# A change to a kernel

A Trainium2 kernel in raw Bass. Each change is traced through the code before it is run; then its result is given, and at the end why.

## The inputs

From the reference program:

~~~python
kernel_name = 'mk_seq_postln_d2_jaxref_r8_15b184'
~~~

The reference program's inputs, by name, type and shape:

~~~text
L0_attn_x: float32 [4, 1024, 128]
L0_attn_Wqkv: float32 [384, 128]
L0_attn_Wout: float32 [128, 128]
L0_ffn_Wg: float32 [8, 128]
L0_ffn_W1: float32 [8, 256, 128]
L0_ffn_W2: float32 [8, 256, 128]
L0_ffn_W3: float32 [8, 128, 256]
L1_attn_w_qkv: float32 [384, 128]
L1_attn_w_out: float32 [128, 128]
L1_attn_b_out: float32 [128]
L1_ffn_rW1: float32 [128, 256]
L1_ffn_rb1: float32 [256]
L1_ffn_rW2: float32 [256, 4]
L1_ffn_rb2: float32 [4]
L1_ffn_We1: float32 [4, 128, 512]
L1_ffn_be1: float32 [4, 512]
L1_ffn_We2: float32 [4, 512, 128]
L1_ffn_be2: float32 [4, 128]
~~~

## The kernel

This version passes the check below. Parts that the changes do not touch are left out, as marked.

~~~python
from contextlib import ExitStack
import numpy as np
import concourse.bass as bass
from concourse import mybir
ALU = mybir.AluOpType
ACT = mybir.ActivationFunctionType
AXX = mybir.AxisListType.X
F32 = mybir.dt.float32
F32R = mybir.dt.float32r
U32 = mybir.dt.uint32
P = 128
B, T, D, H = 4, 1024, 128, 16
DK = D // H
NTOK = B * T
CH = 512
TPC = CH // P
CPB = T // CH
KT = T // P
NT = NTOK // P
HG = 4
G = H // HG
NG = B * G
SLOT = 32
E0, F0 = 8, 256
E1, F1 = 4, 512
NH = E0 * F0 // P
assert NH == E1 * F1 // P
SCALE = float(DK) ** -0.5
CLIP = 10.0
EPS = 1e-5
NS = 2
NP = 4
AHEAD = 3
VW = P + SLOT
LO = 16
def steps_of(causal):
    out = []
    for qc in range(CPB):
        for kt in range(KT if not causal else (qc + 1) * TPC):
            for hp in range(HG // 2):
                q0 = max(qc * CH, kt * P) if causal else qc * CH
                out.append([qc, kt, hp, q0, (qc + 1) * CH - q0, False])
        out[-1][5] = True
    return out
class Layer:
    def __init__(self, n, sem):
        self.n = n
        self.causal = n == 0
        self.steps = steps_of(self.causal)
        self.S = len(self.steps)
        assert self.S % NP == 0 and self.S % NS == 0
        self.last = [s for s, x in enumerate(self.steps) if x[5]]
        self.k_rows = 4 * DK if self.causal else 3 * DK + 2
        self.hi_on = ["dve" if self.causal and s % 4 == 1 else "act" for s in range(self.S)]
        self.lo_on = ["pool" if (s % 4 == 3 if self.causal else s % 2 == 1) else "dve" for s in range(self.S)]
        self.norm_prev, self.norm_0 = 2, self.last[0] + 3
        self.max_from = 2
        self.turn = [] if self.causal else [24, 25]
        self.jobs0 = 1 + len(self.turn)
        self.jobs = 2 + len(self.turn)
        self.max_jobs = 0 if self.causal else KT * HG * 2
        self.v_used = [max(s for s, x in enumerate(self.steps) if x[1] == kt) for kt in range(KT)]
        self.stacks_loaded = [sem(f"l{n}_stacks_loaded{p}") for p in range(2)]
        self.v_staged = sem(f"l{n}_v_staged")
        self.scores_ready = sem(f"l{n}_scores_ready")
        self.exp_done = sem(f"l{n}_exp_done")
        self.act_hi = sem(f"l{n}_act_hi")
        self.dve_hi = sem(f"l{n}_dve_hi") if self.causal else None
        self.dve_lo = sem(f"l{n}_dve_lo")
        self.pool_lo = sem(f"l{n}_pool_lo")
        self.pv_done = sem(f"l{n}_pv_done")
        self.o_free = sem(f"l{n}_o_free")
        self.o_saved = sem(f"l{n}_o_saved")
        self.spare_ready = sem(f"l{n}_spare_ready")
        self.spare_free = sem(f"l{n}_spare_free")
        self.chain = sem(f"l{n}_chain")
        self.normed = sem(f"l{n}_normed")
        if self.causal:
            self.clip_done = sem(f"l{n}_clip_done")
        else:
# ... lines 81 to 84 left out
    def spare_base(self, i):
        return self.jobs0 + len(self.turn) + self.jobs * (i - 1)
    def max_jobs_at(self, s):
        if self.causal or s < self.max_from:
            return range(0)
        k = s - self.max_from
        return range(min(3 * k, self.max_jobs), min(3 * (k + 1), self.max_jobs))
    def count(self, on, who, i, s):
        return i * on.count(who) + on[:s + 1].count(who)
    def around(self, i, s, prev, nxt):
        if s < 0:
            return (i - 1, s + self.S) if prev else None
        if s >= self.S:
            return (i + 1, s - self.S) if nxt else None
        return i, s
class Chain:
    def __init__(self, eng, sem):
        self.eng, self.sem, self.base, self.n = eng, sem, 0, 0
    def at(self, base):
        self.base, self.n = base, 0
    def link(self, ins, apart=None):
        self.n += 1
        ins.then_inc(self.sem, 1)
        self.eng.wait_ge(self.sem, self.base + self.n)
        if apart is not None:
            self.eng.sem_inc(apart, 1)
def build_program(nc, d, out):
    with ExitStack() as ctx:
        def sb(name, shape, dt=F32):
            return ctx.enter_context(nc.sbuf_tensor(name, shape, dt))
        def sem(name):
            return ctx.enter_context(nc.semaphore(name))
        bank = [ctx.enter_context(nc.psum_tensor(f"bank{i}", [P, CH], F32)) for i in range(4)]
        score = [ctx.enter_context(nc.psum_tensor(f"score{i}", [P, 2, CH], F32)) for i in range(NS)]
        hbank = [score[0][:, 0, :], score[0][:, 1, :], score[1][:, 0, :], score[1][:, 1, :]]
        ident = sb("ident", [P, P])
        tri = sb("tri", [P, P])
# ... lines 122 to 126 left out
        b_o1 = sb("b_o1", [P, D])
        wg = sb("wg", [P, E0])
        w1 = sb("w1", [P, E0, F0])
        w2 = sb("w2", [P, E0, F0])
        w3 = sb("w3", [P, NH, P])
        rw1 = sb("rw1", [P, F0])
        rb1 = sb("rb1", [P, 2])
        rw2 = sb("rw2", [P, 2, E1])
        rb2 = sb("rb2", [P, E1])
        we1 = sb("we1", [P, E1, F1])
        be1 = sb("be1", [P, NH])
        we2 = sb("we2", [P, NH, P])
        be2 = sb("be2", [E1, D])
        x_tm = sb("x_tm", [P, NT, D])
        v_all = sb("v_all", [P, NT, D])
        o_tm = sb("o_tm", [P, NT, D])
        st6 = sb("st6", [P, TPC, 6])
        mv = sb("mv", [P, TPC, 2])
        rstd = sb("rstd", [P, TPC])
        mhalf = sb("mhalf", [P, TPC])
        sc8 = sb("sc8", [P, TPC, 8])
        mx8 = sb("mx8", [P, TPC, 8])
        ix8 = sb("ix8", [P, TPC, 8], U32)
        ixf = sb("ixf", [P, TPC, 8])
        lead = sb("lead", [P, TPC])
        e_sm = sb("e_sm", [P, TPC, E1])
        p12 = sb("p12", [P, 2, TPC])
        gts = sb("gts", [P, 2, TPC, 8])
        v_st_shape = [P, KT, HG * VW]
        with ExitStack() as overlay:
            def osb(name, shape, dt=F32):
                return overlay.enter_context(nc.sbuf_tensor(name, shape, dt))
            k_st = [osb(f"k_st{p}", [P, T], F32R) for p in range(2)]
            q_st = [osb(f"q_st{p}", [P, T], F32R) for p in range(2)]
            v_st = osb("v_st", v_st_shape, F32R)
            probs = [osb(f"probs{p}", [P, 2, CH]) for p in range(NP)]
            p_hi = [osb(f"p_hi{p}", [P, 2, CH], F32R) for p in range(NP)]
            p_lo = [osb(f"p_lo{p}", [P, 2, CH], F32R) for p in range(NP)]
            o_sb = osb("o_sb", [P, CH])
            o_lo = osb("o_lo", [P, TPC, HG, DK])
            o_sum = osb("o_sum", [P, TPC, HG, DK])
            o_rcp = osb("o_rcp", [P, TPC, HG])
            negmax_h = osb("negmax_h", [P, KT, HG, 2])
            negmax = osb("negmax", [P, KT, HG])
            negmax2 = osb("negmax2", [P, KT, 2 * HG])
            negmax_t = osb("negmax_t", [2 * HG, T], F32R)
        with ExitStack() as overlay:
            xs = [osb(f"xs{i}", [P, TPC, D]) for i in range(2)]
            xt = [osb(f"xt{i}", [P, CH]) for i in range(2)]
            os_ = osb("os_", [P, TPC, D])
            ot = osb("ot", [P, CH])
            rope_a = osb("rope_a", [P, T])
            rope_b = osb("rope_b", [P, T])
            gate_bc = osb("gate_bc", [P, E0, CH])
            act_s = [osb(f"act_s{i}", [P, CH]) for i in range(2)]
            lin_u = [osb(f"lin_u{i}", [P, CH]) for i in range(2)]
            hid = [osb(f"hid{i}", [P, CH]) for i in range(2)]
            y_sb = osb("y_sb", [P, CH])
            res = osb("res", [P, TPC, D])
            rot = [osb(f"rot{i}", [P, CH]) for i in range(4)]
            qk_hi = [osb(f"qk_hi{i}", [P, CH]) for i in range(2)]
            qk_lo = [osb(f"qk_lo{i}", [P, CH]) for i in range(2)]
            rh = osb("rh", [P, 2, CH])
            gate_t = osb("gate_t", [E0, CH])
        q_scr = [nc.dram_tensor(f"q_scr{n}", [B, 4, P, T], F32, kind="Internal").ap() for n in range(2)]
        k_scr = [nc.dram_tensor(f"k_scr{n}", [B, 4, P, T], F32, kind="Internal").ap() for n in range(2)]
        const_loaded = sem("const_loaded")
        w_loaded = sem("w_loaded")
        fills = sem("fills")
        apart = sem("apart")
        v_upper = sem("v_upper")
        FILLS = 2
        apart_pool = sem("apart_pool")
        ones_stored = sem("ones_stored")
        layers = [Layer(n, sem) for n in range(2)]
        class Stage:
            def __init__(self, n):
                self.x_turned = sem(f"st{n}_x_turned")
                self.xt_ready = sem(f"st{n}_xt_ready")
                self.qkv_ready = sem(f"st{n}_qkv_ready")
                self.halves_hi = sem(f"st{n}_halves_hi")
                self.halves_lo = sem(f"st{n}_halves_lo")
                self.v_saved = sem(f"st{n}_v_saved")
                self.stored = sem(f"st{n}_stored")
                self.done = sem(f"st{n}_done")
                if n == 0:
                    self.x_in = sem("st0_x_in")
# ... lines 214 to 244 left out
                    self.rot_sum = sem("st1_rot_sum")
                    self.xt2_turned = sem("st1_xt2_turned")
                    self.xt2_ready = sem("st1_xt2_ready")
                else:
                    self.rh_ready = sem("st2_rh_ready")
        stages = [Stage(n) for n in range(3)]
        block = ctx.enter_context(nc.Block())
        CONSTS = [(ident, "ident"), (tri, "tri"), (expert_row, "expert_row"),
                  (iota8, "iota8"), (w_qkv0, "w_qkv0"), (w_o[0], "w_o0"), (w_o[1], "w_o1")]
        WEIGHTS = [(w_qkv1, "w_qkv1"), (wg, "wg"), (w1, "w1"),
                   (w2, "w2"), (w3, "w3"), (rw1, "rw1"), (rb1, "rb1"), (rw2, "rw2"), (we1, "we1"),
                   (be1, "be1"), (we2, "we2"), (be2, "be2")]
        ALL_CONSTS = 16 * (len(CONSTS) + 1)
        ALL_W = 16 * (len(WEIGHTS) + 4)
        x_tiles = d["x"].rearrange("(t p) c -> p t c", p=P)
        out_tiles = out.rearrange("(t p) c -> p t c", p=P)
        def bg(i):
            return i // G, i % G
        def o_bank(L, qc):
            return bank[qc] if L.causal else bank[0]
        def pe_max_job(pe, L, i, p, m):
            qt, j, half = m // (HG * 2), m // 2 % HG, m % 2
            pe.wait_ge(L.smax_free, i * L.max_jobs + m + 1)
            r = slice(SLOT * j, SLOT * j + 3 * DK)
            nc.tensor.matmul(bank[1 + m % 2][:, :], q_st[p][r, qt * P:(qt + 1) * P],
                             k_st[p][r, half * CH:(half + 1) * CH],
                             start=True, stop=True).then_inc(L.smax_ready, 1)
        def pe_turn(pe, L, i, half, job):
            if half == 0:
                pe.wait_ge(L.negmax_ready, i + 1)
            pe.wait_ge(L.spare_free, job + 1)
            for t in range(TPC):
                last = nc.tensor.transpose(bank[3][0:2 * HG, t * P:(t + 1) * P],
                                           negmax2[:, half * TPC + t, :], ident[:, :])
            last.then_inc(L.spare_ready, 1)
        def pe_norm(pe, L, chunk, job):
            pe.wait_ge(L.o_saved, chunk + 1)
            pe.wait_ge(L.spare_free, job + 1)
            for t in range(TPC):
                last = nc.tensor.transpose(bank[3][:, t * P:(t + 1) * P], o_sb[:, t * P:(t + 1) * P], ident[:, :])
            last.then_inc(L.spare_ready, 1)
        def pe_scores(pe, L, i, p, s):
            qc, kt, hp, q0, w, _ = L.steps[s]
            pe.wait_ge(L.exp_done, i * L.S + s + 1)
            for a in range(2):
                j = 2 * hp + a
                r = slice(SLOT * j, SLOT * j + L.k_rows)
                last = nc.tensor.matmul(score[s % NS][:, a, 0:w], k_st[p][r, kt * P:(kt + 1) * P],
                                        q_st[p][r, q0:q0 + w], start=True, stop=True)
            last.then_inc(L.scores_ready, 1)
        def pe_loaded(pe, L, i, p):
            if L.causal:
                pe.wait_ge(L.stacks_loaded[p], 16 * 2 * HG * (i // 2 + 1))
            else:
                pe.wait_ge(L.aug_loaded[p], 16 * 2 * (i // 2 + 1))
        def pe_values(pe, L, i, s):
            qc, kt, hp, q0, w, last_step = L.steps[s]
            if L.hi_on[s] == "act":
                pe.wait_ge(L.act_hi, L.count(L.hi_on, "act", i, s))
            lo = L.dve_lo if L.lo_on[s] == "dve" else L.pool_lo
            pe.wait_ge(lo, L.count(L.lo_on, L.lo_on[s], i, s))
            if hp == 0 and L.steps.index([x for x in L.steps if x[1] == kt][0]) == s:
                pe.wait_ge(L.v_staged, KT * i + kt + 1)
            if kt == 0 and hp == 0:
                pe.wait_ge(L.o_free, CPB * i + qc + 1)
            for a in range(2):
                j = 2 * hp + a
# ... lines 312 to 317 left out
        def pe_round(pe, L, i, p, prev, nxt):
            base = L.spare_base(i) if prev else len(L.turn)
            n0 = 1 if prev else 0
            for s in range(L.S):
# ... lines 322 to 327 left out
                if nxt:
                    if s == L.max_from and not L.causal:
                        pe.wait_ge(L.stacks_loaded[1 - p], 16 * 2 * HG * ((i + 1) // 2 + 1))
                    for m in L.max_jobs_at(s):
                        pe_max_job(pe, L, i + 1, 1 - p, m)
# ... lines 333 to 339 left out
        def pe_attention(pe, L):
            pe.wait_ge(L.stacks_loaded[0], 16 * 2 * HG)
            if not L.causal:
                for m in range(L.max_jobs):
                    pe_max_job(pe, L, 0, 0, m)
                for h in range(2):
                    pe_turn(pe, L, 0, h, h)
            pe_loaded(pe, L, 0, 0)
            for s in range(AHEAD):
                pe_scores(pe, L, 0, 0, s)
            pe_round(pe, L, 0, 0, False, True)
            with pe.Fori(0, NG // 2 - 1) as u:
                pe_round(pe, L, 2 * u + 1, 1, True, True)
                pe_round(pe, L, 2 * u + 2, 0, True, True)
            pe_round(pe, L, NG - 1, 1, True, False)
            pe_norm(pe, L, CPB * NG - 1, L.spare_base(NG - 1) + 2)
        def act_exp(act, L, i, s):
            w = L.steps[s][4]
            act.wait_ge(L.scores_ready, i * L.S + s + 1)
            act.wait_ge(L.pv_done, i * L.S + s + 1)
            nc.scalar.activation(probs[s % NP][:, :, 0:w], score[s % NS][:, :, 0:w], ACT.Exp,
                                 scale=SCALE).then_inc(L.exp_done, 1)
        def wait_probs(eng, L, i, s):
            if L.causal:
                eng.wait_ge(L.clip_done, i * L.S + s + 1)
            else:
                eng.wait_ge(L.exp_done, NS + i * L.S + s + 1)
        def act_hi(act, L, i, s):
            if L.hi_on[s] != "act":
                return
            w = L.steps[s][4]
            wait_probs(act, L, i, s)
            nc.scalar.activation(p_hi[s % NP][:, :, 0:w], probs[s % NP][:, :, 0:w],
                                 ACT.Copy).then_inc(L.act_hi, 1)
        def act_turn(act, L, half, job):
            act.wait_ge(L.spare_ready, job + 1)
            nc.scalar.activation(negmax_t[:, half * CH:(half + 1) * CH], bank[3][0:2 * HG, :],
                                 ACT.Copy).then_inc(L.spare_free, 1)
# ... lines 378 to 391 left out
        def act_attention(act, L):
            if not L.causal:
                act_turn(act, L, 0, 0)
                act_turn(act, L, 1, 1)
            for s in range(AHEAD):
                act_exp(act, L, 0, s)
                if not L.causal or s < AHEAD - 1:
                    act_hi(act, L, 0, s)
            act_round(act, L, 0, 0, False, True)
            with act.Fori(0, NG // 2 - 1) as u:
                act_round(act, L, 2 * u + 1, 1, True, True)
                act_round(act, L, 2 * u + 2, 0, True, True)
            act_round(act, L, NG - 1, 1, True, False)
        dve_chain = [None]
        def dve_clip(dve, L, i, s):
            qc, kt, hp, q0, w, _ = L.steps[s]
            dve.wait_ge(L.exp_done, NS + i * L.S + s + 1)
            e = probs[s % NP]
            ins = nc.vector.tensor_scalar(e[:, :, 0:w], e[:, :, 0:w], float(np.exp(-CLIP)),
# ... lines 411 to 416 left out
        def dve_hi(dve, L, i, s):
            if L.hi_on[s] != "dve":
                return
            w = L.steps[s][4]
            wait_probs(dve, L, i, s)
            nc.vector.tensor_copy(p_hi[s % NP][:, :, 0:w], probs[s % NP][:, :, 0:w]).then_inc(L.dve_hi, 1)
        def lower_half(eng, engine, L, i, s, who, done):
            if L.lo_on[s] != who:
                return
# ... lines 426 to 428 left out
            engine.tensor_tensor(p_lo[s % NP][:, :, 0:w], probs[s % NP][:, :, 0:w],
                                 p_hi[s % NP][:, :, 0:w].bitcast(F32), ALU.subtract).then_inc(done, 1)
        def dve_norm(dve, L, job, tile, g):
            c = dve_chain[0]
# ... lines 433 to 439 left out
            nc.vector.tensor_tensor(dst, o_sum[:, :, :, :],
                                    o_rcp[:, :, :, None].broadcast_to([P, TPC, HG, DK]),
                                    ALU.mult).then_inc(L.normed, 1)
        def dve_max_job(dve, L, i, m):
            qt, j, half = m // (HG * 2), m // 2 % HG, m % 2
            dve.wait_ge(L.smax_ready, i * L.max_jobs + m + 1)
            nc.vector.tensor_reduce(negmax_h[:, qt, j, half:half + 1], bank[1 + m % 2][:, :], AXX, ALU.max,
                                    negate=True).then_inc(L.smax_free, 1)
        def dve_negmax(dve, L, i):
            dve.wait_ge(L.smax_free, NS + (i + 1) * L.max_jobs)
            c = dve_chain[0]
            c.link(nc.vector.tensor_tensor(negmax[:, :, :], negmax_h[:, :, :, 0], negmax_h[:, :, :, 1], ALU.min))
            c.link(nc.vector.tensor_copy(negmax2[:, :, 0:HG].bitcast(F32R), negmax[:, :, :]))
            nc.vector.tensor_tensor(negmax2[:, :, HG:2 * HG].bitcast(F32R), negmax[:, :, :],
                                    negmax2[:, :, 0:HG], ALU.subtract).then_inc(L.negmax_ready, 1)
        def clips(L, steps):
            return sum(L.causal and L.steps[s][3] == L.steps[s][1] * P for s in steps)
        def links(L, prev, nxt):
            n = 2 * (1 + prev) + (2 if nxt and not L.causal else 0)
            return n + clips(L, range(0 if nxt else AHEAD, L.S))
        def dve_round(dve, L, i, prev, nxt):
# ... lines 461 to 463 left out
            for s, (qc, kt, hp, q0, w, last_step) in enumerate(L.steps):
# ... lines 465 to 472 left out
                if last_step:
                    dve.wait_ge(L.pv_done, NP + i * L.S + s + 1)
                    nc.vector.tensor_copy(o_sb[:, :], o_bank(L, qc)[:, :]).then_inc(L.o_saved, 1)
                    dve.wait_ge(L.o_saved, CPB * i + qc + 1)
                    dve.sem_inc(L.o_free, 1)
                if nxt:
# ... lines 479 to 487 left out
        def dve_attention(dve, L):
            c = dve_chain[0] = Chain(dve, L.chain)
            if not L.causal:
                for m in range(L.max_jobs):
                    dve_max_job(dve, L, 0, m)
                dve_negmax(dve, L, 0)
            for s in range(AHEAD):
                if L.causal:
                    dve_clip(dve, L, 0, s)
                dve_hi(dve, L, 0, s)
                if s < AHEAD - 1:
                    lower_half(dve, nc.vector, L, 0, s, "dve", L.dve_lo)
            dve_round(dve, L, 0, False, True)
            total = c.n
            per = links(L, True, True)
            with dve.Fori(0, NG // 2 - 1) as u:
                for k in range(2):
                    c.at(total + (2 * u + k) * per)
                    dve_round(dve, L, 2 * u + 1 + k, True, True)
                    assert c.n == per
            total += (NG - 2) * per
            c.at(total)
            dve_round(dve, L, NG - 1, True, False)
            dve_norm(dve, L, L.spare_base(NG - 1) + 2, (B - 1) * KT + TPC, G - 1)
        def pool_stage_v(pool, L, i, kt):
            b, g = bg(i)
            src = v_all[:, bass.ds(b * KT + kt, 1), bass.ds(g * HG * DK, HG * DK)].rearrange(
                "p t (j c) -> p (t j) c", c=DK)
            dst = v_st[:, kt, :].rearrange("p (j c) -> p j c", c=VW)
            nc.gpsimd.tensor_copy(dst[:, :, 0:DK], src).then_inc(v_upper, 1)
            pool.wait_ge(v_upper, L.n * NG * KT + KT * i + kt + 1)
            pool.sem_inc(apart_pool, 1)
            nc.gpsimd.tensor_tensor(dst[:, :, LO:LO + DK], src, dst[:, :, 0:DK].bitcast(F32),
                                    ALU.subtract).then_inc(L.v_staged, 1)
        def pool_round(pool, L, i, prev, nxt):
            for s in range(L.S):
                ahead = L.around(i, s + AHEAD - 1, prev, nxt)
                if ahead:
                    lower_half(pool, nc.gpsimd, L, *ahead, "pool", L.pool_lo)
                if nxt:
                    for kt in range(KT):
                        if L.v_used[kt] == s - 1 or (s == L.S - 1 and L.v_used[kt] == s):
                            pool.wait_ge(L.pv_done, NP + i * L.S + L.v_used[kt] + 1)
                            pool_stage_v(pool, L, i + 1, kt)
        def pool_attention(pool, L):
            nc.gpsimd.memset(v_st[:, :, :].bitcast(F32), 0.0).then_inc(fills, 1)
            pool.wait_ge(fills, FILLS + 2 * L.n + 1)
            nc.gpsimd.memset(v_st[:, :, :].bitcast(F32).rearrange("p t (j c) -> p t j c", c=VW)[:, :, :, DK:DK + 1],
                             1.0).then_inc(fills, 1)
            pool.wait_ge(fills, FILLS + 2 * L.n + 2)
            for kt in range(KT):
                pool_stage_v(pool, L, 0, kt)
            for s in range(AHEAD - 1):
                lower_half(pool, nc.gpsimd, L, 0, s, "pool", L.pool_lo)
            pool_round(pool, L, 0, False, True)
            with pool.Fori(0, NG // 2 - 1) as u:
                pool_round(pool, L, 2 * u + 1, True, True)
                pool_round(pool, L, 2 * u + 2, True, True)
            pool_round(pool, L, NG - 1, True, False)
        def sp_load_stacks(sp, L, i, p):
            b, g = bg(i)
            for scr, st, terms in ((k_scr, k_st, 4), (q_scr, q_st, 4 if L.causal else 3)):
                for j in range(HG):
                    src = scr[L.n][bass.ds(b, 1), 0:terms, bass.ds(g * HG * DK + j * DK, DK), :]
                    sp.dma_start(st[p][SLOT * j:SLOT * j + terms * DK, :].bitcast(F32),
                                 src.rearrange("b t c n -> (b t) c n")).then_inc(L.stacks_loaded[p], 16)
        def sp_load_aug(sp, L, i, p):
            sp.wait_ge(L.spare_free, 1 + (len(L.turn) if isinstance(i, int) and i == 0
                                          else L.spare_base(i)))
            for k in range(2):
                r = 3 * DK + k
                sp.dma_start(q_st[p][r:r + SLOT * (HG - 1) + 1:SLOT, :].bitcast(F32),
                             negmax_t[k * HG:(k + 1) * HG, :].bitcast(F32)).then_inc(L.aug_loaded[p], 16)
        def sp_attention(sp, L):
            sp_load_stacks(sp, L, 0, 0)
            if not L.causal:
                sp_load_aug(sp, L, 0, 0)
            sp_load_stacks(sp, L, 1, 1)
            if not L.causal:
                sp_load_aug(sp, L, 1, 1)
            with sp.Fori(0, NG // 2 - 1) as u:
                for k in range(2):
                    i = 2 * u + 2 + k
                    sp.wait_ge(L.scores_ready, (i - 1) * L.S)
                    sp_load_stacks(sp, L, i, k)
                    if not L.causal:
                        sp_load_aug(sp, L, i, k)
        def pe_turn_tiles(dst, src):
            for t in range(TPC):
                last = nc.tensor.transpose(dst[:, t * P:(t + 1) * P], src[:, t, :], ident[:, :])
            return last
        def pe_qkv(pe, st, c, w, x, rope):
# ... lines 580 to 585 left out
            last.then_inc(st.qkv_ready, 1)
        def sp_store_halves(sp, st, n, c, b, hh):
            sp.wait_ge(st.halves_lo, 2 * (c + 1))
            sp.wait_ge(st.halves_hi, 2 * (c + 1))
            for a, scr, order in ((0, q_scr, "hhll" if n == 0 else "hhl"), (1, k_scr, "hlhl" if n == 0 else "hlh")):
                for t, what in enumerate(order):
                    src = qk_hi[a] if what == "h" else qk_lo[a]
                    dst = scr[n][bass.ds(b, 1), t, :, hh * CH:(hh + 1) * CH].rearrange("b c n -> (b c) n")
                    sp.dma_start(dst, src[:, :]).then_inc(st.stored, 16)
        STORES = [8 * 16, 6 * 16]
        def dve_layernorm(dve, c_, x, o, pool_wait, pool_sig, val):
# ... lines 597 to 608 left out
        def pool_rstd(pool, pc, wait, sig, val):
            pool.wait_ge(wait, val)
            pool.sem_inc(apart_pool, 1)
            pc.link(nc.gpsimd.tensor_scalar(rstd[:, :], mv[:, :, 1], EPS, None, ALU.add))
            nc.gpsimd.tensor_tensor(rstd[:, :], rstd[:, :], mhalf[:, :], ALU.pow).then_inc(sig, 1)
        HPC = NH
        def pe_ffn_h(pe, st, c, n, layer):
# ... lines 616 to 639 left out
        YPC = [HPC, HPC + 1]
        def experts(layer):
            return E0 if layer == 0 else E1
        def pe_end_stage(pe, st, c, layer, hh):
            pe.wait_ge(st.o_in, c + 1)
            pe_turn_tiles(bank[3], os_).then_inc(st.o_turned, 1)
            pe.wait_ge(st.ot_ready, c + 1)
            for t in range(TPC):
                last = nc.tensor.matmul(bank[2][:, t * P:(t + 1) * P], ot[:, t * P:(t + 1) * P], w_o[layer][:, :],
                                        start=True, stop=True)
            last.then_inc(st.o_proj, 1)
            pe.wait_ge(st.norm, c + 1)
            pe_turn_tiles(bank[3], xs[0]).then_inc(st.x_turned, 1)
            pe.wait_ge(st.xt_ready, c + 1)
            if layer == 0:
                for t in range(TPC):
                    last = nc.tensor.matmul(bank[1][:, t * 8:t * 8 + 8], xt[0][:, t * P:(t + 1) * P], wg[:, :],
                                            start=True, stop=True)
                last.then_inc(st.router_in, 1)
            else:
                for f in range(2):
                    last = nc.tensor.matmul(hbank[f], rw1[:, f * P:(f + 1) * P], xt[0][:, :], start=True, stop=True)
                last.then_inc(st.h_ready, 1)
                pe.wait_ge(st.rh_ready, c + 1)
                for t in range(TPC):
                    for f in range(2):
                        last = nc.tensor.matmul(bank[1][:, t * E1:(t + 1) * E1], rh[:, f, t * P:(t + 1) * P],
                                                rw2[:, f, :], start=(f == 0), stop=(f == 1))
                last.then_inc(st.router_in, 1)
            pe.wait_ge(st.gates, c + 1)
            for t in range(TPC):
                last = nc.tensor.transpose(bank[2][0:8, t * P:(t + 1) * P], gts[:, 0, t, :], ident[:, :])
            last.then_inc(st.gates_turned, 1)
            pe.wait_ge(st.gate_t, c + 1)
            n_e = experts(layer)
            for e in range(n_e):
                pe.wait_ge(st.gbc_saved, c * n_e + e + 1)
                nc.tensor.matmul(bank[1 + e % 2][:, :], expert_row[:, e, :], gate_t[:, :], start=True,
                                 stop=True).then_inc(st.gbc_ready, 1)
            pe_ffn(pe, st, c, layer)
            pe.wait_ge(st.y_saved, c + 1)
            for t in range(TPC):
                last = nc.tensor.transpose(bank[3][:, t * P:(t + 1) * P], y_sb[:, t * P:(t + 1) * P], ident[:, :])
            last.then_inc(st.y_turned, 1)
            if layer == 0:
                pe.wait_ge(st.norm2, c + 1)
                pe_turn_tiles(bank[3], xs[1]).then_inc(st.xt2_turned, 1)
                pe.wait_ge(st.xt2_ready, c + 1)
                pe_qkv(pe, st, c, w_qkv1, xt[1], True)
        def act_end_stage(act, st, c, layer, hh):
            act.wait_ge(st.o_turned, c + 1)
            nc.scalar.activation(ot[:, :], bank[3][:, :], ACT.Copy).then_inc(st.ot_ready, 1)
            act.wait_ge(st.x_turned, c + 1)
            nc.scalar.activation(xt[0][:, :], bank[3][:, :], ACT.Copy).then_inc(st.xt_ready, 1)
            if layer == 1:
                act.wait_ge(st.h_ready, c * (HPC + 1) + 1)
                for f in range(2):
                    last = nc.scalar.activation(rh[:, f, :], hbank[f], ACT.Gelu, bias=rb1[:, f:f + 1])
                last.then_inc(st.rh_ready, 1)
            act.wait_ge(st.gate_pre, c + 1)
            if layer == 0:
                nc.scalar.activation(p12[:, 1, :], lead[:, :], ACT.Exp).then_inc(st.gate_exp, 1)
            else:
                nc.scalar.activation(e_sm[:, :, :], sc8[:, :, 0:E1], ACT.Exp).then_inc(st.gate_exp, 1)
            act.wait_ge(st.gates_turned, c + 1)
            nc.scalar.activation(gate_t[:, :], bank[2][0:8, :], ACT.Copy).then_inc(st.gate_t, 1)
            n_e = experts(layer)
            for e in range(n_e):
                act.wait_ge(st.gbc_ready, c * n_e + e + 1)
                nc.scalar.activation(gate_bc[:, e, :], bank[1 + e % 2][:, :], ACT.Copy).then_inc(st.gbc_saved, 1)
            for n in range(HPC):
                act.wait_ge(st.h_ready, (c * HPC + n + 1) if layer == 0 else (c * (HPC + 1) + n + 2))
                if n >= 2:
                    act.wait_ge(st.hid_ready, c * HPC + n - 1)
                if layer == 0:
                    nc.scalar.activation(act_s[n % 2][:, :], hbank[n % 2], ACT.Silu).then_inc(st.s_done, 1)
                else:
                    nc.scalar.activation(act_s[n % 2][:, :], hbank[n % 2], ACT.Gelu,
                                         bias=be1[:, n:n + 1]).then_inc(st.s_done, 1)
            act.wait_ge(st.y_done, (c + 1) * YPC[layer])
            nc.scalar.activation(y_sb[:, :], bank[0][:, :], ACT.Copy).then_inc(st.y_saved, 1)
            if layer == 0:
                act.wait_ge(st.xt2_turned, c + 1)
                nc.scalar.activation(xt[1][:, :], bank[3][:, :], ACT.Copy).then_inc(st.xt2_ready, 1)
                for a in range(2):
                    act.wait_ge(st.rot_sum, 2 * c + a + 1)
                    nc.scalar.activation(qk_hi[a][:, :].bitcast(F32R), rot[2 * a][:, :], ACT.Copy).then_inc(st.halves_hi, 1)
        LINKS = [12, 15]
        def dve_gates(dve, ch, st, c, layer):
# ... lines 729 to 763 left out
            nc.vector.tensor_tensor(gts[:, 0, :, :], gts[:, 0, :, :], gts[:, 1, :, :], ALU.add).then_inc(st.gates, 1)
        def dve_rope_halves(dve, st, c, hh):
            dve.wait_ge(st.qkv_ready, c + 1)
            for a in range(2):
                nc.vector.tensor_tensor(rot[2 * a][:, :], hbank[2 * a], rope_a[:, hh * CH:(hh + 1) * CH], ALU.mult)
                nc.vector.tensor_tensor(rot[2 * a + 1][:, :], hbank[2 * a + 1], rope_b[:, hh * CH:(hh + 1) * CH],
                                        ALU.mult).then_inc(st.rot_done, 1)
        def dve_end_stage(dve, st, c, layer, hh, tile):
            ch = dve_chain[0]
            dve.wait_ge(st.done, c + 1)
            xv = x_tm[:, bass.ds(tile, TPC), :]
            dve.sem_inc(apart, 1)
            nc.vector.tensor_copy(os_[:, :, :], o_tm[:, bass.ds(tile, TPC), :]).then_inc(st.o_in, 1)
            dve.wait_ge(st.o_proj, c + 1)
            dve.sem_inc(apart, 1)
            ch.link(nc.vector.tensor_tensor(res[:, :, :], xv, bank[2][:, :].rearrange("p (t c) -> p t c", c=D),
                                            ALU.add))
            if layer == 1:
                ch.link(nc.vector.tensor_tensor(res[:, :, :], res[:, :, :],
                                                b_o1[:, None, :].broadcast_to([P, TPC, D]), ALU.add))
            dve_layernorm(dve, ch, res, xs[0], st.stats, st.rstd, c + 1).then_inc(st.norm, 1)
            dve_gates(dve, ch, st, c, layer)
            n_e = experts(layer)
            dve.wait_ge(st.gbc_saved, NS + (c + 1) * n_e)
            for n in range(HPC):
                e = n * n_e // HPC
                dve.wait_ge(st.s_done, NS + c * HPC + n + 1)
                if n >= 2:
                    dve.wait_ge(st.y_done, c * YPC[layer] + n - 1)
                if layer == 0:
                    nc.vector.tensor_tensor(lin_u[n % 2][:, :], hbank[2 + n % 2], gate_bc[:, e, :],
                                            ALU.mult).then_inc(st.u_done, 1)
                    dve.wait_ge(st.u_done, NS + c * HPC + n + 1)
                    nc.vector.tensor_tensor(hid[n % 2][:, :], act_s[n % 2][:, :], lin_u[n % 2][:, :],
                                            ALU.mult).then_inc(st.hid_ready, 1)
                else:
                    nc.vector.tensor_tensor(hid[n % 2][:, :], act_s[n % 2][:, :], gate_bc[:, e, :],
                                            ALU.mult).then_inc(st.hid_ready, 1)
            dve.wait_ge(st.y_turned, c + 1)
            ch.link(nc.vector.tensor_tensor(res[:, :, :], xs[0][:, :, :],
                                            bank[3][:, :].rearrange("p (t c) -> p t c", c=D), ALU.add))
            dve_layernorm(dve, ch, res, xs[1], st.stats2, st.rstd2, c + 1).then_inc(st.norm2, 1)
            if layer == 0:
                dve.wait_ge(st.norm2, c + 1)
                dve.sem_inc(apart, 1)
                nc.vector.tensor_copy(xv, xs[1][:, :, :]).then_inc(st.x_kept, 1)
                dve_rope_halves(dve, st, c, hh)
                nc.vector.tensor_copy(v_all[:, bass.ds(tile, TPC), :],
                                      bank[0][:, :].rearrange("p (t c) -> p t c", c=D)).then_inc(st.v_saved, 1)
                for a in range(2):
                    dve.wait_ge(st.halves_hi, 2 * c + a + 1)
                    nc.vector.tensor_tensor(qk_lo[a][:, :].bitcast(F32R), rot[2 * a][:, :], qk_hi[a][:, :],
                                            ALU.subtract).then_inc(st.halves_lo, 1)
        def pool_end_stage(pool, pc, st, c, layer):
            pool_rstd(pool, pc, st.stats, st.rstd, c + 1)
            pool_rstd(pool, pc, st.stats2, st.rstd2, c + 1)
            if layer == 0:
                for a in range(2):
                    pool.wait_ge(st.rot_done, 2 * c + a + 1)
                    nc.gpsimd.tensor_tensor(rot[2 * a][:, :], rot[2 * a][:, :], rot[2 * a + 1][:, :],
                                            ALU.add).then_inc(st.rot_sum, 1)
        @block.sync
        def _(sp):
            for t, name in CONSTS:
                sp.dma_start(t[tuple(slice(None) for _ in t.shape)], d[name]).then_inc(const_loaded, 16)
            sp.dma_start(x_tm[:, :, :], x_tiles).then_inc(const_loaded, 16)
            for t, name in WEIGHTS:
                sp.dma_start(t[tuple(slice(None) for _ in t.shape)], d[name]).then_inc(w_loaded, 16)
            sp.dma_start(b_o1[:, :], d["b_o1"].broadcast_to([P, D])).then_inc(w_loaded, 16)
            sp.dma_start(rb2[:, :], d["rb2"].broadcast_to([P, E1])).then_inc(w_loaded, 16)
            sp.wait_ge(fills, FILLS)
            for b in range(B):
                for hh in range(2):
                    sp.dma_start(k_scr[1][b, 3, :, hh * CH:(hh + 1) * CH],
                                 gate_bc[:, 0, :]).then_inc(ones_stored, 16)
            sp.wait_ge(ones_stored, 16 * 2 * B)
            st = stages[0]
            with sp.Fori(0, B) as b:
                for hh in range(2):
                    c = 2 * b + hh
                    sp.wait_ge(st.x_turned, c + 1)
                    sp.dma_start(xs[0][:, :, :], x_tiles[:, bass.ds(c * TPC, TPC), :]).then_inc(st.x_in, 16)
                    sp_store_halves(sp, st, 0, c, b, hh)
            sp.wait_ge(st.stored, STORES[0] * 2 * B)
            sp_attention(sp, layers[0])
            sp.wait_ge(layers[0].normed, CPB * NG)
            sp.dma_start(rope_a[:, :], d["rope_a"]).then_inc(w_loaded, 16)
            sp.dma_start(rope_b[:, :], d["rope_b"]).then_inc(w_loaded, 16)
            st = stages[1]
            with sp.Fori(0, B) as b:
                for hh in range(2):
                    c = 2 * b + hh
                    sp_store_halves(sp, st, 1, c, b, hh)
                    sp.wait_ge(st.stored, STORES[1] * (c + 1))
                    sp.wait_ge(st.v_saved, c + 1)
                    sp.wait_ge(st.x_kept, c + 1)
                    sp.sem_inc(st.done, 1)
            sp_attention(sp, layers[1])
            st = stages[2]
            with sp.Fori(0, 2 * B) as c:
                sp.wait_ge(st.norm2, c + 1)
                sp.dma_start(out_tiles[:, bass.ds(c * TPC, TPC), :], xs[1][:, :, :]).then_inc(st.stored, 16)
                sp.wait_ge(st.stored, 16 * (c + 1))
                sp.sem_inc(st.done, 1)
        @block.gpsimd
        def _(pool):
            nc.gpsimd.memset(gate_bc[:, 0, :], 1.0).then_inc(fills, 1)
            nc.gpsimd.memset(mhalf[:, :], -0.5).then_inc(fills, 1)
            pool.wait_ge(stages[0].v_saved, 2 * B)
            pool_attention(pool, layers[0])
            pc = Chain(pool, stages[1].pool_chain)
            with pool.Fori(0, 2 * B) as c:
                pc.at(2 * c)
                pool_end_stage(pool, pc, stages[1], c, 0)
            pool.wait_ge(stages[1].v_saved, 2 * B)
            pool_attention(pool, layers[1])
            pc = Chain(pool, stages[2].pool_chain)
            with pool.Fori(0, 2 * B) as c:
                pc.at(2 * c)
                pool_end_stage(pool, pc, stages[2], c, 1)
        @block.scalar
        def _(act):
            act.wait_ge(const_loaded, ALL_CONSTS)
            st = stages[0]
            with act.Fori(0, 2 * B) as c:
                act.wait_ge(st.x_turned, c + 2)
                nc.scalar.activation(xt[0][:, :], bank[3][:, :], ACT.Copy).then_inc(st.xt_ready, 1)
                act.wait_ge(st.qkv_ready, c + 1)
                act.wait_ge(st.done, c + 1)
                for a in range(2):
                    nc.scalar.activation(qk_hi[a][:, :].bitcast(F32R), hbank[a], ACT.Copy).then_inc(st.halves_hi, 1)
            act_attention(act, layers[0])
            act.wait_ge(w_loaded, ALL_W)
            with act.Fori(0, 2 * B) as c:
                act_end_stage(act, stages[1], c, 0, 0)
            act_attention(act, layers[1])
            with act.Fori(0, 2 * B) as c:
                act_end_stage(act, stages[2], c, 1, 0)
        @block.vector
        def _(dve):
            for L in layers:
                dve.sem_inc(L.exp_done, NS)
                dve.sem_inc(L.pv_done, NP)
                dve.sem_inc(L.o_free, 1)
                dve.sem_inc(L.spare_free, 1)
            dve.sem_inc(layers[1].smax_free, NS)
            for st in stages[1:]:
                dve.sem_inc(st.s_done, NS)
                dve.sem_inc(st.gbc_saved, NS)
                dve.sem_inc(st.done, 1)
            dve.sem_inc(stages[1].u_done, NS)
            dve.sem_inc(stages[0].x_turned, 1)
            dve.sem_inc(stages[0].done, 1)
            dve.wait_ge(const_loaded, ALL_CONSTS)
            dve.wait_ge(fills, FILLS)
            st = stages[0]
            with dve.Fori(0, 2 * B) as c:
                dve.wait_ge(st.qkv_ready, c + 1)
                for a in range(2):
                    dve.wait_ge(st.halves_hi, 2 * c + a + 1)
                    nc.vector.tensor_tensor(qk_lo[a][:, :].bitcast(F32R), hbank[a], qk_hi[a][:, :],
                                            ALU.subtract).then_inc(st.halves_lo, 1)
                nc.vector.tensor_copy(v_all[:, bass.ds(c * TPC, TPC), :],
                                      bank[0][:, :].rearrange("p (t c) -> p t c", c=D)).then_inc(st.v_saved, 1)
                dve.wait_ge(st.stored, STORES[0] * (c + 1))
                dve.wait_ge(st.v_saved, c + 1)
                dve.sem_inc(st.done, 1)
            dve_attention(dve, layers[0])
            dve.wait_ge(w_loaded, ALL_W)
            dve.wait_ge(layers[0].normed, CPB * NG)
            ch = dve_chain[0] = Chain(dve, stages[1].chain)
            with dve.Fori(0, B) as b:
                for hh in range(2):
                    c = 2 * b + hh
                    ch.at(c * LINKS[0])
                    dve_end_stage(dve, stages[1], c, 0, hh, c * TPC)
                    assert ch.n == LINKS[0], ch.n
            dve_attention(dve, layers[1])
            dve.wait_ge(layers[1].normed, CPB * NG)
            ch = dve_chain[0] = Chain(dve, stages[2].chain)
            ch.link(nc.vector.memset(sc8[:, :, E1:8], -1.0))
            with dve.Fori(0, 2 * B) as c:
                ch.at(1 + c * LINKS[1])
                dve_end_stage(dve, stages[2], c, 1, 0, c * TPC)
                assert ch.n == LINKS[1], ch.n
        @block.tensor
        def _(pe):
            pe.wait_ge(const_loaded, ALL_CONSTS)
            pe.wait_ge(fills, FILLS)
            st = stages[0]
            with pe.Fori(0, 2 * B) as c:
                pe.wait_ge(st.x_in, 16 * (c + 1))
                pe_turn_tiles(bank[3], xs[0]).then_inc(st.x_turned, 1)
                pe.wait_ge(st.xt_ready, c + 1)
                pe.wait_ge(st.done, c + 1)
                pe_qkv(pe, st, c, w_qkv0, xt[0], False)
            pe.wait_ge(st.v_saved, 2 * B)
            pe_attention(pe, layers[0])
            pe.wait_ge(w_loaded, ALL_W)
            with pe.Fori(0, 2 * B) as c:
                pe_end_stage(pe, stages[1], c, 0, 0)
            pe.wait_ge(stages[1].done, 2 * B + 1)
            pe_attention(pe, layers[1])
            with pe.Fori(0, 2 * B) as c:
                pe_end_stage(pe, stages[2], c, 1, 0)
_IN_NAMES = ["x", "ident", "tri", "expert_row", "iota8", "w_qkv0", "w_qkv1", "w_o0", "w_o1", "rope_a",
             "rope_b", "b_o1", "wg", "w1", "w2", "w3", "rw1", "rb1", "rw2", "rb2", "we1", "be1", "we2", "be2"]
def _layout(i):
    f = np.float32
    a = {k: np.asarray(v) for k, v in i.items()}
    c = np.ascontiguousarray
    o = {"x": a["L0_attn_x"].reshape(NTOK, D), "ident": np.eye(P, dtype=f)}
    o["tri"] = np.triu(np.ones((P, P), f))
# ... lines 977 to 980 left out
    o["iota8"] = np.tile(np.arange(E0, dtype=f), (P, 1))
# ... lines 982 to 990 left out
    o["rope_a"] = c(np.tile(np.concatenate([cos, sin]), (H, 1)))
    o["rope_b"] = c(np.tile(np.concatenate([-sin, cos]), (H, 1)))
# ... lines 993 to 1008 left out
def kernel(**inputs):
# ... lines 1010 to 1013 left out
    aps = {k: nc.dram_tensor(f"in_{k}", arrays[f"in_{k}"].shape, F32, kind="ExternalInput").ap() for k in _IN_NAMES}
    out = nc.dram_tensor("out_dram", (NTOK, D), F32, kind="ExternalOutput").ap()
# ... lines 1016 to 1019 left out
~~~

## The check

Each version is built for the chip and then run in the instruction-level simulator with its race detector on. The run must end, and the outputs must be finite and agree with the reference within bounds. A version can fail by a data race, a semaphore race, a deadlock, NaN or inf, wrong values, a read of memory that it has not written, or a refusal by the build. The simulator fills memory that was never written with NaN and refuses most reads of bytes that still belong to an earlier tile.

## Change 1, to the kernel above

~~~diff
--- before.py
+++ after.py
@@ -50,7 +50,6 @@
         self.S = len(self.steps)
         assert self.S % NP == 0 and self.S % NS == 0
         self.last = [s for s, x in enumerate(self.steps) if x[5]]
-        self.k_rows = 4 * DK if self.causal else 3 * DK + 2
         self.hi_on = ["dve" if self.causal and s % 4 == 1 else "act" for s in range(self.S)]
         self.lo_on = ["pool" if (s % 4 == 3 if self.causal else s % 2 == 1) else "dve" for s in range(self.S)]
         self.norm_prev, self.norm_0 = 2, self.last[0] + 3
@@ -61,6 +60,7 @@
         self.max_jobs = 0 if self.causal else KT * HG * 2
         self.v_used = [max(s for s, x in enumerate(self.steps) if x[1] == kt) for kt in range(KT)]
         self.stacks_loaded = [sem(f"l{n}_stacks_loaded{p}") for p in range(2)]
+        self.zeroed = sem(f"l{n}_zeroed")
         self.v_staged = sem(f"l{n}_v_staged")
         self.scores_ready = sem(f"l{n}_scores_ready")
         self.exp_done = sem(f"l{n}_exp_done")
@@ -133,9 +133,7 @@
         rb1 = sb("rb1", [P, 2])
         rw2 = sb("rw2", [P, 2, E1])
         rb2 = sb("rb2", [P, E1])
-        we1 = sb("we1", [P, E1, F1])
         be1 = sb("be1", [P, NH])
-        we2 = sb("we2", [P, NH, P])
         be2 = sb("be2", [E1, D])
         x_tm = sb("x_tm", [P, NT, D])
         v_all = sb("v_all", [P, NT, D])
@@ -156,7 +154,7 @@
         with ExitStack() as overlay:
             def osb(name, shape, dt=F32):
                 return overlay.enter_context(nc.sbuf_tensor(name, shape, dt))
-            k_st = [osb(f"k_st{p}", [P, T], F32R) for p in range(2)]
+            k_st = [osb(f"k_st{p}", [P, HG, T], F32R) for p in range(2)]
             q_st = [osb(f"q_st{p}", [P, T], F32R) for p in range(2)]
             v_st = osb("v_st", v_st_shape, F32R)
             probs = [osb(f"probs{p}", [P, 2, CH]) for p in range(NP)]
@@ -187,15 +185,18 @@
             qk_hi = [osb(f"qk_hi{i}", [P, CH]) for i in range(2)]
             qk_lo = [osb(f"qk_lo{i}", [P, CH]) for i in range(2)]
             rh = osb("rh", [P, 2, CH])
+            we1 = osb("we1", [P, E1, F1])
+            we2 = osb("we2", [P, NH, P])
             gate_t = osb("gate_t", [E0, CH])
         q_scr = [nc.dram_tensor(f"q_scr{n}", [B, 4, P, T], F32, kind="Internal").ap() for n in range(2)]
         k_scr = [nc.dram_tensor(f"k_scr{n}", [B, 4, P, T], F32, kind="Internal").ap() for n in range(2)]
         const_loaded = sem("const_loaded")
         w_loaded = sem("w_loaded")
+        experts1_loaded = sem("experts1_loaded")
         fills = sem("fills")
         apart = sem("apart")
         v_upper = sem("v_upper")
-        FILLS = 2
+        FILLS = 3
         apart_pool = sem("apart_pool")
         ones_stored = sem("ones_stored")
         layers = [Layer(n, sem) for n in range(2)]
@@ -252,8 +253,8 @@
         CONSTS = [(ident, "ident"), (tri, "tri"), (expert_row, "expert_row"),
                   (iota8, "iota8"), (w_qkv0, "w_qkv0"), (w_o[0], "w_o0"), (w_o[1], "w_o1")]
         WEIGHTS = [(w_qkv1, "w_qkv1"), (wg, "wg"), (w1, "w1"),
-                   (w2, "w2"), (w3, "w3"), (rw1, "rw1"), (rb1, "rb1"), (rw2, "rw2"), (we1, "we1"),
-                   (be1, "be1"), (we2, "we2"), (be2, "be2")]
+                   (w2, "w2"), (w3, "w3"), (rw1, "rw1"), (rb1, "rb1"), (rw2, "rw2"),
+                   (be1, "be1"), (be2, "be2")]
         ALL_CONSTS = 16 * (len(CONSTS) + 1)
         ALL_W = 16 * (len(WEIGHTS) + 4)
         x_tiles = d["x"].rearrange("(t p) c -> p t c", p=P)
@@ -265,9 +266,8 @@
         def pe_max_job(pe, L, i, p, m):
             qt, j, half = m // (HG * 2), m // 2 % HG, m % 2
             pe.wait_ge(L.smax_free, i * L.max_jobs + m + 1)
-            r = slice(SLOT * j, SLOT * j + 3 * DK)
-            nc.tensor.matmul(bank[1 + m % 2][:, :], q_st[p][r, qt * P:(qt + 1) * P],
-                             k_st[p][r, half * CH:(half + 1) * CH],
+            nc.tensor.matmul(bank[1 + m % 2][:, :], q_st[p][:, qt * P:(qt + 1) * P],
+                             k_st[p][:, j, half * CH:(half + 1) * CH],
                              start=True, stop=True).then_inc(L.smax_ready, 1)
         def pe_turn(pe, L, i, half, job):
             if half == 0:
@@ -288,9 +288,8 @@
             pe.wait_ge(L.exp_done, i * L.S + s + 1)
             for a in range(2):
                 j = 2 * hp + a
-                r = slice(SLOT * j, SLOT * j + L.k_rows)
-                last = nc.tensor.matmul(score[s % NS][:, a, 0:w], k_st[p][r, kt * P:(kt + 1) * P],
-                                        q_st[p][r, q0:q0 + w], start=True, stop=True)
+                last = nc.tensor.matmul(score[s % NS][:, a, 0:w], k_st[p][:, j, kt * P:(kt + 1) * P],
+                                        q_st[p][:, q0:q0 + w], start=True, stop=True)
             last.then_inc(L.scores_ready, 1)
         def pe_loaded(pe, L, i, p):
             if L.causal:
@@ -530,6 +529,8 @@
                             pool.wait_ge(L.pv_done, NP + i * L.S + L.v_used[kt] + 1)
                             pool_stage_v(pool, L, i + 1, kt)
         def pool_attention(pool, L):
+            for p in range(2):
+                nc.gpsimd.memset(k_st[p][:, :, :].bitcast(F32), 0.0).then_inc(L.zeroed, 1)
             nc.gpsimd.memset(v_st[:, :, :].bitcast(F32), 0.0).then_inc(fills, 1)
             pool.wait_ge(fills, FILLS + 2 * L.n + 1)
             nc.gpsimd.memset(v_st[:, :, :].bitcast(F32).rearrange("p t (j c) -> p t j c", c=VW)[:, :, :, DK:DK + 1],
@@ -546,10 +547,11 @@
             pool_round(pool, L, NG - 1, True, False)
         def sp_load_stacks(sp, L, i, p):
             b, g = bg(i)
-            for scr, st, terms in ((k_scr, k_st, 4), (q_scr, q_st, 4 if L.causal else 3)):
-                for j in range(HG):
-                    src = scr[L.n][bass.ds(b, 1), 0:terms, bass.ds(g * HG * DK + j * DK, DK), :]
-                    sp.dma_start(st[p][SLOT * j:SLOT * j + terms * DK, :].bitcast(F32),
+            for j in range(HG):
+                r = slice(SLOT * j, SLOT * (j + 1))
+                for scr, dst in ((k_scr, k_st[p][r, j, :]), (q_scr, q_st[p][r, :])):
+                    src = scr[L.n][bass.ds(b, 1), :, bass.ds(g * HG * DK + j * DK, DK), :]
+                    sp.dma_start(dst.bitcast(F32),
                                  src.rearrange("b t c n -> (b t) c n")).then_inc(L.stacks_loaded[p], 16)
         def sp_load_aug(sp, L, i, p):
             sp.wait_ge(L.spare_free, 1 + (len(L.turn) if isinstance(i, int) and i == 0
@@ -559,10 +561,12 @@
                 sp.dma_start(q_st[p][r:r + SLOT * (HG - 1) + 1:SLOT, :].bitcast(F32),
                              negmax_t[k * HG:(k + 1) * HG, :].bitcast(F32)).then_inc(L.aug_loaded[p], 16)
         def sp_attention(sp, L):
+            sp.wait_ge(L.zeroed, 1)
             sp_load_stacks(sp, L, 0, 0)
+            sp.wait_ge(L.zeroed, 2)
+            sp_load_stacks(sp, L, 1, 1)
             if not L.causal:
                 sp_load_aug(sp, L, 0, 0)
-            sp_load_stacks(sp, L, 1, 1)
             if not L.causal:
                 sp_load_aug(sp, L, 1, 1)
             with sp.Fori(0, NG // 2 - 1) as u:
@@ -836,7 +840,9 @@
                 for hh in range(2):
                     sp.dma_start(k_scr[1][b, 3, :, hh * CH:(hh + 1) * CH],
                                  gate_bc[:, 0, :]).then_inc(ones_stored, 16)
-            sp.wait_ge(ones_stored, 16 * 2 * B)
+                    sp.dma_start(q_scr[1][b, 3, :, hh * CH:(hh + 1) * CH],
+                                 gate_bc[:, 1, :]).then_inc(ones_stored, 16)
+            sp.wait_ge(ones_stored, 16 * 4 * B)
             st = stages[0]
             with sp.Fori(0, B) as b:
                 for hh in range(2):
@@ -859,6 +865,9 @@
                     sp.wait_ge(st.x_kept, c + 1)
                     sp.sem_inc(st.done, 1)
             sp_attention(sp, layers[1])
+            sp.wait_ge(layers[1].normed, CPB * NG)
+            sp.dma_start(we1[:, :, :], d["we1"]).then_inc(experts1_loaded, 16)
+            sp.dma_start(we2[:, :, :], d["we2"]).then_inc(experts1_loaded, 16)
             st = stages[2]
             with sp.Fori(0, 2 * B) as c:
                 sp.wait_ge(st.norm2, c + 1)
@@ -868,6 +877,7 @@
         @block.gpsimd
         def _(pool):
             nc.gpsimd.memset(gate_bc[:, 0, :], 1.0).then_inc(fills, 1)
+            nc.gpsimd.memset(gate_bc[:, 1, :], 0.0).then_inc(fills, 1)
             nc.gpsimd.memset(mhalf[:, :], -0.5).then_inc(fills, 1)
             pool.wait_ge(stages[0].v_saved, 2 * B)
             pool_attention(pool, layers[0])
@@ -964,6 +974,7 @@
                 pe_end_stage(pe, stages[1], c, 0, 0)
             pe.wait_ge(stages[1].done, 2 * B + 1)
             pe_attention(pe, layers[1])
+            pe.wait_ge(experts1_loaded, 16 * 2)
             with pe.Fori(0, 2 * B) as c:
                 pe_end_stage(pe, stages[2], c, 1, 0)
 _IN_NAMES = ["x", "ident", "tri", "expert_row", "iota8", "w_qkv0", "w_qkv1", "w_o0", "w_o1", "rope_a",
~~~

### Trace

1. The diff, in order:
 - `k_rows` goes; semaphore `zeroed` appears per layer.
 - `we1`, `we2` leave persistent SBUF for the second overlay, before `gate_t`.
 - `k_st` grows from `[P, T]` to `[P, HG, T]`, moving every later buffer of the first overlay.
 - `experts1_loaded` appears; `FILLS` is 3; `WEIGHTS` loses two entries.
 - `pe_max_job` and `pe_scores` contract over 128 partitions with `k_st[p][:, j, ...]`.
 - `pool_attention` memsets both `k_st` first, incrementing `zeroed`.
 - `sp_load_stacks` loads four terms for q and k; `sp_attention` waits on `zeroed` and loads stack 1 before aug 0.
 - `q_scr[1][:, 3]` is filled from `gate_bc[:, 1, :]`, newly memset to 0.
 - SP loads `we1`, `we2` after layer 1's `normed`; PE waits for them.

2. Space. The first overlay grows 24576 bytes per partition and becomes 118464; the second becomes 92160. Persistent buffers shrink 16384. Net growth is about 8 KiB, and the full total depends on shapes in the omitted lines 122 to 126. No refusal can be read from the printed code.

3. Offsets within the shared overlay, in bytes per partition. First overlay: `k_st0` 0–16384, `k_st1` 16384–32768, `q_st0` to 36864, `q_st1` to 40960, `v_st` (8·4·160·4 = 20480) 40960–61440, `probs` 61440–77824, `p_hi` to 94208. Second overlay: `xs` 0–4096, `xt` to 8192, `os_` to 10240, `ot` to 12288, `rope_a` to 16384, `rope_b` to 20480, `gate_bc` to 36864, `act_s` to 40960, `lin_u` to 45056, `hid` to 49152, `y_sb` to 51200, `res` to 53248, `rot` 53248–61440, `qk_hi` to 65536, `qk_lo` to 69632, `rh` to 73728, `we1` to 81920, `we2` to 90112. Before the change `v_st` was 16384–36864, over `rope_b` and `gate_bc`; now it lies over part of `lin_u`, then `hid`, `y_sb`, `res` and all four `rot` tiles.

4. Constants: `gate_bc[:, 1, :]` is written by Pool before SP passes `fills` at 3. Eight k stores and eight q stores at 16 each give 256 = `16 * 4 * B`. Pool's later waits are 4, 5 for layer 0 and 6, 7 for layer 1, matching three fills plus two per layer. `ALL_W` = 16·(10 + 4), and ten listed weights plus `b_o1`, `rb2`, `rope_a`, `rope_b` supply 14. The counts agree.

5. Full-height contraction: is every row defined? `k_st` is zero outside the slot of head j, and slot rows come from four terms of 8 rows. `q_st` rows 0–127 are all covered by four slot loads of 32 rows. In layer 1 q term 3 is 0, so rows 24–31 contribute 0 × 1 during the max jobs; later rows 24 and 25 receive `negmax_t`, with k term 3 equal to ones. The other heads' rows meet zeros in `k_st`. The values are the old ones.

6. Do `sp_load_aug` and `sp_load_stacks` now write the same q rows unordered? Aug 0 waits `spare_free` at 3, raised by `act_turn` after `spare_ready`, which PE raises after `negmax_ready`, after all max jobs, after `stacks_loaded[0]` reached 128. For i = 1 the chain runs through the jobs before `spare_base(1)` in the same way, subject to lines omitted from `pe_round` and `act_round`. The stack's DMA has landed before the overwrite.

7. `zeroed`: memset 0 raises it to 1, memset 1 to 2, both on Pool, whose cores each take instructions in order. SP's waits of 1 and 2 precede the loads of stacks 0 and 1. No other increment exists.

8. Layer 0's new memsets. Pool waits `stages[0].v_saved` at 8. The eighth increment follows DVE's wait on `qkv_ready`, hence PE's last reads of `xs[0]` and `xt[0]`. The stores from `gate_bc` ended before SP's first x load into `xs[0]`. `rot` is unused in stage 0, while `qk_hi` and `qk_lo` lie beyond 61440, outside all three memset targets. Layer 0 is ordered.

9. Layer 1's `k_st` memsets, bytes 0–32768, after `pool.wait_ge(stages[1].v_saved, 2 * B)`. In the last chunk, c = 7, DVE copies `xs[1]` into `xv`, then multiplies with `rope_a` and `rope_b`, then issues the copy that raises `v_saved` to 8. The Trainium skill's VectorE page makes its queue strict FIFO, with each operation normally starting after the previous pipe drains; Pool's own `rot_done` waits also cover the rope reads. PE's reads of `xs[1]` and `xt[1]` precede `qkv_ready`. These regions are idle.

10. Layer 1's `v_st` memset, bytes 40960–61440. Is everything at those bytes finished at `v_saved` = 8? `hid`, `y_sb` and `res` were consumed before `norm2`. `rot` is different. On DVE, after the `v_all` copy with `.then_inc(st.v_saved, 1)`, comes
 `dve.wait_ge(st.halves_hi, 2 * c + a + 1)` and
 `nc.vector.tensor_tensor(qk_lo[a]..., rot[2 * a][:, :], qk_hi[a][:, :], ALU.subtract).then_inc(st.halves_lo, 1)`.
 For c = 7 these wait for 15 and 16 and read `rot[0]` (53248–55296) and `rot[2]` (57344–59392). They are issued after the instruction that releases Pool.

11. Does another edge bring Pool behind those reads? Its last stage 1 work is `rot_sum` 15 and 16, which ACT awaits before `nc.scalar.activation(qk_hi[a]..., rot[2 * a][:, :], ACT.Copy)`. That edge runs from Pool to ACT, not back. `halves_hi` is awaited by DVE and SP, `halves_lo` by SP, and `st.done` by PE and DVE. Pool waits on none of them. After `v_saved` it issues the two `k_st` memsets with no wait, then `nc.gpsimd.memset(v_st[:, :, :].bitcast(F32), 0.0)`; its first wait, on `fills`, follows that write. SP's waits on `stored` protect the stack loads, not Pool's write.

12. So ACT's and DVE's reads of `rot[0]` and `rot[2]` in chunk 7 have no semaphore order against Pool's write of the same bytes. The two `k_st` memsets of 4096 elements each will probably delay the write past the reads, which may keep the values right, but delay is not an order. In the old layout those bytes belonged to `p_hi`, written only after the stack loads and scores, thus behind SP's `stored`.

13. Remaining place: `we1` and `we2` land on `probs3` and `p_hi`. SP waits `normed` at 32, behind the final `o_saved` and therefore PE's last probability reads. PE waits `experts1_loaded` at 32, which only those two DMAs raise; the FFN lines reading them are omitted. This is closed.

14. Weighing: counts, values, new operands and the two `zeroed` waits hold. The enlarged `k_st` slides `v_st` onto `rot`, and `v_saved` releases Pool before the last readers of `rot` finish. That missing order exists on every schedule, so the forecast is a reported data race between Pool's layer 1 `v_st` memset and the ACT and DVE reads of `rot`. The remaining doubt is the overlay's actual placement.

Verdict before the run: it fails with a data race (chance of passing: 10 in 100).

### Result

The version failed with a data race.

~~~text
RaceCondition: Single-core race (core 0)
WRITE(v_st) without proper synchronization with prior op READ(rot0) which is Activation instruction #951, but this WRITE is only synchronized with Activation instructions through #950.
Prior Instruction I-2423 : ACT Activation wait:S[st1_rot_sum]>=R[Activation_tmp_2420] out=[dt.float32r@qk_hi0_set:[[512, 128], [1, 512]]] in=[dt.float32@rot0_set:[[512, 128], [1, 512]], 0, 1, 0] func=ActivationFunctionType.Copy  update:S[st1_halves_hi]++1
Current Instruction I-1097 :  PL Memset out=[dt.float32@v_st_set:[[5120, 128], [1, 5120]]] mode=Const constant=0  update:S[fills]++1
~~~

## Trying a fix

Steps 10 to 12 found this fault. I-1097 is Pool's layer 1 `v_st` memset; I-2423 is ACT's `rot[0]` copy, Activation #951, unordered because Pool's order reaches only #950. A wait on the last `halves_lo` orders ACT's and DVE's reads.

~~~diff
--- before.py
+++ after.py
@@ -887,4 +887,5 @@
                 pool_end_stage(pool, pc, stages[1], c, 0)
             pool.wait_ge(stages[1].v_saved, 2 * B)
+            pool.wait_ge(stages[1].halves_lo, 4 * B)
             pool_attention(pool, layers[1])
             pc = Chain(pool, stages[2].pool_chain)
~~~

Eight chunks raise `halves_lo` twice each, so 16 equals `4 * B`. Each DVE subtraction follows its ACT copy through `halves_hi`; the last increment therefore closes all reads of `rot[0]` and `rot[2]`. Pool's final `rot_sum` precedes the wait, so no cycle arises. Layer 0 never uses `rot` beforehand. A later fault in layer 1 or the `we1` and `we2` reload may still be hidden. Chance of passing: 87 in 100.

The patched version passed the check.

The pass confirms that ordering Pool behind the last `halves_lo` clears the reported race and that no second fault showed behind it in the simulator; the patched version was not run on a chip. The wait is real order. Its place also holds back the two `k_st` memsets, which do not touch `rot`, so their overlap with stage 1's closing reads is given up. In `pool_attention`, a layer 1 wait just before the `v_st` memset would keep it.

## Why change 1 failed

The deciding rule is in the code and the message: the waits that a writer has passed must together place it after every earlier access to its bytes on the other engines. `v_saved` at 8 says that `v_all` is copied, and nothing about the reads of `rot` that ACT and DVE still make for chunk 7.

Before the change `v_st` lay over `rope_b` and `gate_bc`, already idle at that point, so `v_saved` was enough. The skill's overview calls unsynchronised access by two engines a real hazard; on a chip the two `k_st` memsets may hold the write back past the reads (not run), but nothing in the code guarantees it.

The trace in hindsight. The forecast was right. Steps 10 and 11 decided it; the result settles step 14's doubt about placement, since `v_st` and `rot0` do overlap.

Step 3 is false in "over part of `lin_u`": `lin_u` occupies 40960–45056, wholly inside `v_st`. Step 9 is false in "VectorE page makes its queue strict FIFO": the TensorE and PSUM pages state that.

Steps 2, 6 and 13 leaned partly on left-out lines. The patched version, with `k_st`, `zeroed` and the loads unchanged, raised no fault there in the simulator.

To carry over. When a buffer in an overlay changes size or place, recompute which tiles of the other overlay it and each later buffer now cover, and check that the waits before the first write of each together follow the last access to those tiles on every engine and DMA queue, not just the last event of one engine.
